# A change to a kernel

A Trainium2 kernel in Tile. Each change is traced through the code before it is run; then its result is given, and at the end why.

## The inputs

From the reference program:

~~~python
kernel_name = 'mk_adaln_d1_jaxref_r4_bd4b18'
~~~

The reference program's inputs, by name, type and shape:

~~~text
L0_attn_x: float32 [8, 1024, 256]
L0_attn_A: float32 [256, 256]
L0_attn_B: float32 [256, 256]
L0_attn_C: float32 [256, 256]
L0_attn_gamma: float32 [256]
L0_attn_beta: float32 [256]
L0_ffn_wf: float32 [256, 256]
L0_ffn_uf: float32 [256, 256]
L0_ffn_bf: float32 [256]
L0_ffn_wi: float32 [256, 256]
L0_ffn_ui: float32 [256, 256]
L0_ffn_bi: float32 [256]
L0_ffn_wc: float32 [256, 256]
L0_ffn_uc: float32 [256, 256]
L0_ffn_bc: float32 [256]
L0_ffn_wo: float32 [256, 256]
L0_ffn_uo: float32 [256, 256]
L0_ffn_bo: float32 [256]
L0_ffn_in_c: float32 [256]
L0_c: float32 [8, 256]
L0_wmod: float32 [256, 1536]
~~~

## The kernel

This version passes the check below.

~~~python
from collections import deque
from contextlib import ExitStack
import concourse.bass as bass
import concourse.tile as tile
from concourse import mybir
from concourse.masks import make_identity
from concourse._compat import with_exitstack
F32 = mybir.dt.float32
I32 = mybir.dt.int32
AF = mybir.ActivationFunctionType
ALU = mybir.AluOpType
AX = mybir.AxisListType
PSUM = bass.MemoryType.PSUM
DRAM = bass.MemoryType.DRAM
P = 128
NB = 8
S = 1024
D = 256
KC = D // P
J = 16
L = S // J
WARM = 56
UNIT = 8
GROUP = 16
NGROUP = L // GROUP
TOL = 2.0 ** -20
EPS = 1e-5
IDLE = 3
FLOOR = 0.25
@with_exitstack
def adaln_kernel(
    ctx: ExitStack,
    tc: tile.TileContext,
    x: bass.AP,
    A: bass.AP,
    B: bass.AP,
    C: bass.AP,
    gamma: bass.AP,
    beta: bass.AP,
    wf: bass.AP,
    uf: bass.AP,
    bf: bass.AP,
    wi: bass.AP,
    ui: bass.AP,
    bi: bass.AP,
    wc: bass.AP,
    uc: bass.AP,
    bc: bass.AP,
    wo: bass.AP,
    uo: bass.AP,
    bo: bass.AP,
    in_c: bass.AP,
    c: bass.AP,
    wmod: bass.AP,
    out: bass.AP,
):
    nc = tc.nc
    ctx.enter_context(tc.manual_schedule())
    const = ctx.enter_context(tc.tile_pool(name="const", bufs=1))
    big = ctx.enter_context(tc.tile_pool(name="big", bufs=1))
    ld = ctx.enter_context(tc.tile_pool(name="ld", bufs=6))
    late = ctx.enter_context(tc.tile_pool(name="late", bufs=1))
    gates_p = ctx.enter_context(tc.tile_pool(name="gates_p", bufs=5))
    cpool = ctx.enter_context(tc.tile_pool(name="cpool", bufs=2))
    small = ctx.enter_context(tc.tile_pool(name="small", bufs=3))
    dram = ctx.enter_context(tc.tile_pool(name="dram", bufs=1, space=DRAM))
    psum = ctx.enter_context(tc.tile_pool(name="psum", bufs=3, space=PSUM))
    def bank(shape, name, tag="mm", bufs=3):
        n = 1
        for v in shape[1:]:
            n *= v
        t = psum.tile([P, 512], F32, tag=tag, name=name, bufs=bufs)[: shape[0], :n]
        if len(shape) == 3:
            t = t.rearrange("p (a b) -> p a b", a=shape[1])
        return t
    def rec_bank(wide=False):
        return bank([P, KC, NB * J], "rec", *(("mm", 3) if wide else ("rec", 2)))
    def load_tile(name):
        return ld.tile([P, 2, D], F32, tag="ld", name=name)
    T = big.tile([P, KC, NB, L * J], F32, name="T")
    H = big.tile([P, KC, NB, L * J], F32, name="H")
    E = big.tile([P, KC, NB, J + 1], F32, name="E")
    def at_step(s):
        return slice(s * J, (s + 1) * J)
    idle = gates_p.tile([P, 2, D], F32, tag="gate", name="idle")
    nc.vector.memset(idle[:, 0, :], 0.0)
    idle_ps = bank([P, D], "idle_ps", "rec", 2)
    def idle_mm():
        nc.tensor.matmul(idle_ps, idle[:, 0, :P], idle[:, 0, :], start=True, stop=True)
    for _ in range(IDLE):
        idle_mm()
    ident = const.tile([P, P], F32, name="ident")
    make_identity(nc, ident)
    mhalf = const.tile([P, 4], F32, name="mhalf")
    nc.gpsimd.memset(mhalf, -0.5)
    ones = const.tile([P, 1], F32, name="ones")
    nc.gpsimd.memset(ones, 1.0)
    nc.gpsimd.memset(E, 0.0)
    wT = {n: const.tile([P, KC, D], F32, name=f"{n}T") for n in
          ("A", "B", "C", "wf", "uf", "wi", "ui", "wc", "uc", "wo", "uo")}
    bias = {n: const.tile([P, KC], F32, name=f"{n}_col") for n in ("bf", "bi", "bc", "in_c")}
    first = {n: const.tile([P, KC], F32, name=f"{n}_first") for n in ("bf", "bi", "bc")}
    bo_bc = const.tile([P, D], F32, name="bo_bc")
    mods = const.tile([P, 4, NB], F32, name="mods")
    gg = const.tile([P, NB, D], F32, name="gg")
    gbeta = const.tile([P, NB, D], F32, name="gbeta")
    gb = const.tile([P, NB, D], F32, name="gb")
    scT = const.tile([P, KC, NB], F32, name="scT")
    scR = const.tile([P, KC, P], F32, name="scR")
    rows = dram.tile([3, NB * D], F32, name="rows")
    h1_rows = dram.tile([NB, S, D], F32, name="h1_rows")
    def unit_rows(t, b, u):
        return t[b].rearrange("(j s) d -> s j d", j=J)[u * UNIT : (u + 1) * UNIT]
    def by_step(t):
        return t.rearrange("b (j s) d -> (b j) s d", j=J)
    def x_place(u):
        spots = {2: (0, 2), 3: (0, 3), 4: (1, 3)}
        if u in (0, 1):
            return [gates_p.tile([P, 2, D], F32, tag="gate", name=f"x{u}") for _ in range(4)]
        if u in spots:
            k, pair = spots[u]
            t = H[:, k, :, pair * 2 * P : (pair + 1) * 2 * P]
        else:
            t = {5: gg, 6: gbeta, 7: gb}[u]
        return [t[:, :4, :], t[:, 4:, :]]
    def load_mod(col, queue):
        w = load_tile(f"wm_{col}")
        queue.dma_start(w, wmod[:, col * D : (col + 1) * D].rearrange("(k p) j -> p k j", p=P))
        return w
    def load_weight(src, name, queue):
        w = load_tile(f"{name}_nat")
        queue.dma_start(w, src.rearrange("(o p) i -> p o i", p=P))
        return w
    def silu_c():
        pair = load_tile("c_sb")
        c_sb, sig = pair[:NB, 0, :], pair[:NB, 1, :]
        nc.scalar.dma_start(c_sb, c)
        return c_sb, sig
    def silu_t(c_sb, sig):
        nc.scalar.activation(sig, c_sb, AF.Sigmoid)
        nc.vector.tensor_tensor(sig, c_sb, sig, ALU.mult)
        ps = bank([P, KC, NB], "scT_ps")
        for k in range(KC):
            nc.tensor.transpose(ps[:, k, :], sig[:, k * P : (k + 1) * P], ident[:NB, :NB])
        idle_mm()
        nc.vector.tensor_copy(
            scR.rearrange("p k (b j) -> p k b j", b=NB),
            ps.unsqueeze(3).to_broadcast([P, KC, NB, J]),
        )
        nc.scalar.copy(scT, ps)
    def mod_rows(w, i):
        ps = bank([P, D], f"row_ps_{i}", "gate")
        for k in range(KC):
            nc.tensor.matmul(ps, scR[:, k, :], w[:, k, :], start=(k == 0), stop=(k == KC - 1))
        if i == 0:
            nc.scalar.copy(row_mod[:, 0, :], ps)
        else:
            nc.scalar.add(row_mod[:, 1, :], ps, 1.0)
    def mod_cols(w, i, j0):
        ps = bank([P, 2, NB], f"mod_ps_{i}", "gate")
        for o in range(KC):
            for k in range(KC):
                nc.tensor.matmul(
                    ps[:, o, :], w[:, k, o * P : (o + 1) * P], scT[:, k, :],
                    start=(k == 0), stop=(k == KC - 1),
                )
            if o == KC - 1:
                dst = mods[:, j0 + 2 * i : j0 + 2 * i + 2, :]
                if i == 0:
                    nc.scalar.copy(dst, ps)
                else:
                    nc.scalar.add(dst, ps, 1.0)
            yield 4
    def gate_rows(wa, wb, gm):
        ps = bank([NB, 2, D], "gate_ps", "gate")
        for g, w in enumerate((wa, wb)):
            for k in range(KC):
                nc.tensor.matmul(
                    ps[:, g, :], scT[:, k, :], w[:, k, :], start=(k == 0), stop=(k == KC - 1)
                )
        sgn, mag = load_tile("sgn")[:NB, :, :], load_tile("mag")[:NB, :, :]
        nc.vector.tensor_scalar(sgn, ps, 0.0, 2.0, ALU.is_ge, ALU.mult)
        nc.vector.tensor_scalar(sgn, sgn, -1.0, None, ALU.add)
        yield
        nc.vector.tensor_tensor(mag, sgn, ps, ALU.mult)
        yield
        nc.vector.scalar_tensor_tensor(mag, mag, FLOOR, sgn, ALU.max, ALU.mult)
        yield
        for i in range(2):
            nc.vector.tensor_tensor(sgn[:, i, :], mag[:, 0, :], gm[:, i, :], ALU.mult)
        for i, src in enumerate((sgn[:, 0, :], sgn[:, 1, :], mag[:, 1, :])):
            nc.sync.dma_start(rows[i].rearrange("(b d) -> b d", b=NB), src)
    def spread(i):
        dst = (gbeta, gg, gb)[i]
        nc.sync.dma_start(dst.rearrange("p b d -> p (b d)"), rows[(1, 0, 2)[i]].partition_broadcast(P))
    def transposed(name, w, tag, copy=None):
        ps = bank([P, KC, D], f"{name}_ps", tag)
        for k in range(KC):
            for o in range(KC):
                nc.tensor.transpose(
                    ps[:, k, o * P : (o + 1) * P], w[:, o, k * P : (k + 1) * P], ident
                )
            if k == KC - 1:
                (copy or nc.scalar.copy)(wT[name], ps)
            yield 2
    def whole(parts):
        for _ in parts:
            pass
    def first_bias():
        for n, w in (("bf", "uf"), ("bi", "ui"), ("bc", "uc")):
            ps = bank([P, KC], f"{n}_ps", "gate")
            for m in range(KC):
                for k in range(KC):
                    nc.tensor.matmul(
                        ps[:, m : m + 1], wT[w][:, k, m * P : (m + 1) * P],
                        bias["in_c"][:, k : k + 1], start=(k == 0), stop=(k == KC - 1),
                    )
            for m in range(KC):
                nc.scalar.activation(
                    first[n][:, m : m + 1], ps[:, m : m + 1], AF.Identity,
                    bias=bias[n][:, m : m + 1],
                )
            yield 8
    def stats(dst, src, tag):
        st = small.tile([P, 6], F32, tag=f"st{tag}", name=f"st{tag}")
        nc.vector.bn_stats(st, src)
        nc.vector.bn_aggr(dst, st)
    def rstd_of(mv, n, tag):
        v = small.tile([P, n], F32, tag=f"v{tag}", name=f"v{tag}")
        nc.vector.tensor_scalar(v, mv[:, :, 1], EPS, None, ALU.add)
        r = small.tile([P, n], F32, tag=f"r{tag}", name=f"r{tag}", bufs=6)
        nc.gpsimd.tensor_tensor(r, v, mhalf[:, :n], ALU.pow)
        return r
    class FirstNorm:
        def __init__(self, keep=False):
            self.keep, self.tiles, self.ends, self.known, self.tp = keep, [], {}, {}, {}
        def load(self, s0, t):
            n = t.shape[1]
            nc.sync.dma_start(t, by_step(x)[:, s0 : s0 + n, :])
            self.tiles += [(s0 + q, t[:, q, :]) for q in range(n)]
            if self.keep:
                self.ends[s0 + n - 1] = (s0, t)
        def load_unit(self, u):
            for i, t in enumerate(x_place(u)):
                self.load(u * UNIT + i * t.shape[1], t)
        def measure(self, i):
            if i >= len(self.tiles):
                return
            n = 2 if i < 4 else 4
            if i % n == 0:
                self.mv = small.tile([P, 4, 2], F32, tag="mv1", name="mv1")[:, :n, :]
            stats(self.mv[:, i % n, :], self.tiles[i][1], "1")
            if i % n == n - 1:
                r = rstd_of(self.mv, n, "1")
                for q in range(n):
                    self.known[i - i % n + q] = (self.mv[:, q, 0:1], r[:, q : q + 1])
        def shift(self, i):
            if i >= len(self.tiles):
                return
            row, (m, r) = self.tiles[i][1], self.known.pop(i)
            nc.vector.scalar_tensor_tensor(
                row, row, m, row_mod[:, 1, :], ALU.subtract, ALU.mult
            )
            nc.vector.scalar_tensor_tensor(row, row, r, row_mod[:, 0, :], ALU.mult, ALU.add)
            if self.tiles[i][0] in self.ends:
                s0, t = self.ends[self.tiles[i][0]]
                nc.sync.dma_start(by_step(h1_rows)[:, s0 : s0 + t.shape[1], :], t)
        def turn(self, i):
            if i >= len(self.tiles):
                return
            tp = self.tp[i] = bank([P, KC, P], "tp1", "gate")
            for k in range(KC):
                nc.tensor.transpose(
                    tp[:, k, :], self.tiles[i][1][:, k * P : (k + 1) * P], ident
                )
        def place(self, i):
            if i in self.tp:
                nc.scalar.copy(T[:, :, :, at_step(self.tiles[i][0])], split(self.tp.pop(i)))
    def seed_b(s, wide=False):
        ps = rec_bank(wide)
        for k in range(KC):
            for m in range(KC):
                nc.tensor.matmul(
                    ps[:, m, :], wT["B"][:, k, m * P : (m + 1) * P], T[:, k, :, at_step(s)],
                    start=(k == 0 and m == 0), stop=False, skip_group_check=True,
                )
        return ps
    def seed_h(s):
        ps = rec_bank()
        nc.scalar.copy(split(ps), H[:, :, :, at_step(s)])
        return ps
    def split(ps):
        return ps.rearrange("p k (b j) -> p k b j", b=NB)
    def keep_b(ps, s):
        nc.scalar.copy(H[:, :, :, at_step(s)], split(ps))
    def add_a(ps, src):
        for k in range(KC):
            for m in range(KC):
                nc.tensor.matmul(
                    ps[:, m, :], wT["A"][:, k, m * P : (m + 1) * P], src[:, k, :, :],
                    start=False, stop=(k == KC - 1), skip_group_check=True,
                )
    starts, ends = E[:, :, :, 0:J], E[:, :, :, 1 : J + 1]
    class Sweep:
        def __init__(self, keep, direct=0):
            self.keep, self.direct, self.src, self.ps = keep, direct, starts, {}
        def seed(self, s):
            if s < L and s not in self.ps:
                self.ps[s] = seed_b(s) if s < self.direct else seed_h(s)
        def step(self, s):
            ps = self.ps.pop(s)
            add_a(ps, self.src)
            self.seed(s + 1)
            if self.keep:
                dst = H[:, :, :, at_step(s)]
            elif s == L - 1:
                dst = ends
            else:
                dst = split(load_tile("h")[:, :, : NB * J])
            nc.scalar.activation(dst, split(ps), AF.Tanh)
            self.src = dst
    class Behind:
        def __init__(self):
            self.xt, self.py, self.r3, self.po, self.pre, self.o = {}, {}, {}, {}, {}, {}
            self.ct, self.ut, self.h1 = {}, {}, {}
        def at(self, i):
            g, b = divmod(i, NB)
            return g, b, slice(g * 2 * P, (g + 1) * 2 * P)
        def load(self, i, pool=None):
            g, b, _ = self.at(i)
            for name, to, src in (("xt", self.xt, x), ("h1", self.h1, h1_rows)):
                if pool is None:
                    t = to[i] = load_tile(name)
                else:
                    t = to[i] = pool.tile([P, 2, D], F32, tag="gate", name=name)
                for q in range(2):
                    nc.sync.dma_start(t[:, q, :], unit_rows(src, b, 2 * g + q))
        def add_beta(self, i):
            g, b, _ = self.at(i)
            nc.gpsimd.tensor_tensor(
                self.xt[i], self.xt[i],
                gbeta[:, b, :].unsqueeze(1).to_broadcast([P, 2, D]), ALU.add,
            )
        def project(self, i, halves=(0, 1)):
            g, b, _ = self.at(i)
            py = bank([P, len(halves), D], "py")
            self.py[i, halves] = py
            for n, q in enumerate(halves):
                cq = slice((2 * g + q) * P, (2 * g + q + 1) * P)
                for k in range(KC):
                    nc.tensor.matmul(
                        py[:, n, :], H[:, k, b, cq], wT["C"][:, k, :],
                        start=(k == 0), stop=(k == KC - 1),
                    )
        def norms(self, i, halves=(0, 1)):
            g, b, cols = self.at(i)
            py, xt, h1 = self.py.pop((i, halves)), self.xt[i], self.h1[i]
            n = len(halves)
            nc.vector.tensor_tensor(py, py, h1[:, halves[0] : halves[0] + n, :], ALU.add)
            mv = small.tile([P, 2, 2], F32, tag="mv2", name="mv2")[:, :n, :]
            for m in range(n):
                stats(mv[:, m, :], py[:, m, :], "2")
            r = rstd_of(mv, n, "2")
            for m, q in enumerate(halves):
                nc.vector.scalar_tensor_tensor(
                    T[:, q, b, cols], py[:, m, :], mv[:, m, 0:1], gg[:, b, :],
                    ALU.subtract, ALU.mult,
                )
            mv3 = small.tile([P, 2, 2], F32, tag="mv3", name="mv3")[:, :n, :]
            for m, q in enumerate(halves):
                row = xt[:, q, :] if halves == (0,) else H[:, q, b, cols]
                nc.vector.scalar_tensor_tensor(
                    row, T[:, q, b, cols], r[:, m : m + 1], xt[:, q, :], ALU.mult, ALU.add
                )
                stats(mv3[:, m, :], row, "3")
            r3 = rstd_of(mv3, n, "3")
            nmr = small.tile([P, 2], F32, tag="nmr", name="nmr", bufs=6)[:, :n]
            for m, q in enumerate(halves):
                nc.vector.tensor_scalar(
                    nmr[:, m : m + 1], mv3[:, m, 0:1], r3[:, m : m + 1], -1.0, ALU.mult, ALU.mult
                )
                self.r3[i, q] = (nmr[:, m : m + 1], r3[:, m : m + 1])
        def second_rows(self, i):
            g, b, cols = self.at(i)
            for q in range(2):
                nmr, r3 = self.r3.pop((i, q))
                nc.scalar.activation(
                    T[:, q, b, cols], H[:, q, b, cols], AF.Identity, bias=nmr, scale=r3
                )
        def second(self, i):
            g, b, cols = self.at(i)
            tp = bank([P, KC, 2 * P], "tp2")
            for q in range(2):
                for k in range(KC):
                    nc.tensor.transpose(
                        tp[:, k, q * P : (q + 1) * P],
                        T[:, q, b, g * 2 * P + k * P : g * 2 * P + (k + 1) * P], ident,
                    )
            for k in range(KC):
                nc.scalar.activation(
                    T[:, k, b, cols], tp[:, k, :], AF.Identity,
                    bias=mods[:, k, b : b + 1], scale=mods[:, 2 + k, b : b + 1],
                )
        names = (("i", "wi", "ui", "bi", AF.Sigmoid), ("g", "wc", "uc", "bc", AF.Tanh),
                 ("f", "wf", "uf", "bf", AF.Sigmoid))
        def gates_x(self, i, which):
            g, b, cols = self.at(i)
            for n, w, u, bs, func in (self.names[q] for q in which):
                pre = self.pre[i, n] = bank([P, KC, 2 * P], f"p{n}", "gate")
                for m in range(KC):
                    for k in range(KC):
                        nc.tensor.matmul(
                            pre[:, m, :], wT[w][:, k, m * P : (m + 1) * P], T[:, k, b, cols],
                            start=(m == 0 and k == 0), stop=(b == 0 and k == KC - 1),
                            skip_group_check=True,
                        )
        def gates_c(self, i):
            g, b, cols = self.at(i)
            if b == 0:
                self.ct[g] = cpool.tile([P, KC, 2 * P], F32, tag="c", name="ct")
            ct, act = self.ct[g], {}
            for n, w, u, bs, func in self.names:
                pre = self.pre.pop((i, n))
                if b > 0:
                    for m in range(KC):
                        for k in range(KC):
                            nc.tensor.matmul(
                                pre[:, m, :], wT[u][:, k, m * P : (m + 1) * P], ct[:, k, :],
                                start=False, stop=True, skip_group_check=True,
                            )
                act[n] = gates_p.tile([P, KC, 2 * P], F32, tag="gate", name=f"g{n}")
                col = (first if b == 0 else bias)[bs]
                for m in range(KC):
                    nc.scalar.activation(
                        act[n][:, m, :], pre[:, m, :], func, bias=col[:, m : m + 1]
                    )
            nc.gpsimd.tensor_tensor(act["i"], act["i"], act["g"], ALU.mult)
            if b == 0:
                for m in range(KC):
                    nc.vector.scalar_tensor_tensor(
                        ct[:, m, :], act["f"][:, m, :], bias["in_c"][:, m : m + 1],
                        act["i"][:, m, :], ALU.mult, ALU.add,
                    )
            else:
                nc.vector.tensor_tensor(act["f"], act["f"], ct, ALU.mult)
                nc.vector.tensor_tensor(ct, act["f"], act["i"], ALU.add)
        def last_c(self, g):
            ct = self.ct.pop(g)
            pu = bank([P, 2, D], "pu")
            for q in range(2):
                for k in range(KC):
                    nc.tensor.matmul(
                        pu[:, q, :], ct[:, k, q * P : (q + 1) * P], wT["uo"][:, k, :],
                        start=(k == 0), stop=(k == KC - 1),
                    )
            ut = self.ut[g] = late.tile([P, 2, D], F32, tag="ut", name="ut")
            nc.vector.tensor_tensor(ut, pu, bo_bc.unsqueeze(1).to_broadcast([P, 2, D]), ALU.add)
        def out_mm(self, i, tag="mm", split=False):
            g, b, cols = self.at(i)
            po = None
            for q in range(2):
                cq = slice((2 * g + q) * P, (2 * g + q + 1) * P)
                if po is None or split:
                    po = bank([P, 2, D], "po", tag if q == 0 else "mm")
                self.po[i, q] = po
                for k in range(KC):
                    nc.tensor.matmul(
                        po[:, q, :], T[:, k, b, cq], wT["wo"][:, k, :],
                        start=(k == 0), stop=(k == KC - 1),
                    )
        def out_add(self, i):
            g, b, cols = self.at(i)
            po = [self.po.pop((i, q)) for q in range(2)]
            o = self.o[i] = load_tile("o")
            for q in range(2) if po[0] is not po[1] else [slice(0, 2)]:
                src = po[0] if po[0] is po[1] else po[q]
                nc.vector.tensor_tensor(o[:, q], src[:, q], self.ut[g][:, q], ALU.add)
                nc.scalar.activation(o[:, q], o[:, q], AF.Tanh)
        def out_tail(self, i):
            g, b, cols = self.at(i)
            o = self.o.pop(i)
            last = i == NGROUP * NB - 1
            for q in range(2) if last else [slice(0, 2)]:
                row = gb[:, b, :]
                if not last:
                    row = row.unsqueeze(1).to_broadcast([P, 2, D])
                nc.vector.tensor_tensor(o[:, q], o[:, q], row, ALU.mult)
                add = nc.vector if last else nc.gpsimd
                add.tensor_tensor(H[:, q, b, cols], H[:, q, b, cols], o[:, q], ALU.add)
                for h in (q,) if last else range(2):
                    queue = nc.scalar if last and h else nc.sync
                    queue.dma_start(unit_rows(out, b, 2 * g + h), H[:, h, b, cols])
        def run(self, sweep=None, make=None, compare=None):
            n = NGROUP * NB
            lag = 3
            steps = deque(range(GROUP, L)) if sweep is not None else ()
            checks = []
            def step():
                if steps:
                    s = steps.popleft()
                    sweep.step(s)
                    if s == L - 1:
                        checks.append(compare())
            def have(i):
                return 0 <= i < n
            if sweep is None:
                self.load(0)
                self.add_beta(0)
            for t in range(n + lag + NB + 2):
                j, o = t - lag, t - lag - NB
                for check in checks:
                    next(check, None)
                later = have(t + 1) and (sweep is None or t + 1 >= lag)
                if later:
                    self.load(t + 1)
                if have(j):
                    self.gates_c(j)
                early = sweep is not None and t < lag
                if not early:
                    if have(t):
                        self.project(t)
                    step()
                else:
                    step()
                    self.project(t, (1,))
                    nc.gpsimd.tensor_copy(H[:, 0, self.at(t)[1], self.at(t)[2]], self.xt[t][:, 0, :])
                    self.norms(t, (1,))
                    step()
                    make(6 if t < lag - 1 else 99)
                    if have(j + 1):
                        self.gates_x(j + 1, (0,))
                    step()
                    if have(t - 1):
                        self.second_rows(t - 1)
                    make(6)
                    if have(j + 1):
                        self.gates_x(j + 1, (1,))
                    step()
                    if have(t - 1):
                        self.second(t - 1)
                    make(4)
                if have(j + 1):
                    self.gates_x(j + 1, (2,) if early else (0, 1, 2))
                if have(t) and not early:
                    self.norms(t)
                wait = j >= 0 and j % NB == 0
                if have(t - 1) and not early:
                    self.second_rows(t - 1)
                    if not wait:
                        self.second(t - 1)
                last = t == n + lag - 1
                if have(o):
                    if t < n + lag:
                        self.out_mm(o)
                    if wait and have(t - 1):
                        self.second(t - 1)
                    self.out_add(o)
                elif wait and have(t - 1):
                    self.second(t - 1)
                if last:
                    self.out_mm(o + 1, "gate")
                if have(j) and j % NB == NB - 1:
                    self.last_c(j // NB)
                if have(o + 1) and t >= n + lag - 1:
                    if not last:
                        self.out_mm(o + 1, "gate" if t % 2 else "mm", split=o + 2 == n)
                if have(o - 1):
                    self.out_tail(o - 1)
                if later:
                    self.add_beta(t + 1)
                if not early:
                    step()
    c_sb, sig = silu_c()
    norm = FirstNorm(True)
    x1 = x_place(1)
    wm = [load_mod(0, nc.sync), load_mod(1, nc.scalar)]
    norm.load(UNIT, x1[0])
    nat = {"B": load_weight(B, "B", nc.sync)}
    norm.load(UNIT + 2, x1[1])
    nat["A"] = load_weight(A, "A", nc.sync)
    for q in range(2, 4):
        norm.load(UNIT + 2 * q, x1[q])
    for u in range(2, UNIT):
        norm.load_unit(u)
    silu_t(c_sb, sig)
    row_mod = late.tile([P, 2, D], F32, tag="ut", name="row_mod")
    for i in range(2):
        norm.measure(i)
    for i in range(2):
        mod_rows(wm[i], i)
    for n in ("B", "A"):
        whole(transposed(n, nat[n], "mm"))
    for i in range(2):
        norm.shift(i)
        norm.measure(2 + i)
        norm.turn(i)
        norm.place(i)
    norm.measure(4)
    norm.measure(5)
    def gate_tables():
        wa, wb = load_mod(2, nc.sync), load_mod(5, nc.sync)
        gm = load_tile("gm")[:NB, :, :]
        nc.sync.dma_start(gm[:, 0, :], gamma.partition_broadcast(NB))
        nc.sync.dma_start(gm[:, 1, :], beta.partition_broadcast(NB))
        nc.sync.dma_start(bo_bc, bo.partition_broadcast(P))
        for n, v in (("bf", bf), ("bi", bi), ("bc", bc), ("in_c", in_c)):
            nc.sync.dma_start(bias[n], v.rearrange("(k p) -> p k", p=P))
        yield
        yield
        for _ in gate_rows(wa, wb, gm):
            yield
    def weights():
        todo = [("C", C), ("wi", wi), ("wc", wc), ("wf", wf), (3, None), (4, None),
                ("ui", ui), ("uc", uc), ("uf", uf), (None, None), ("wo", wo), ("uo", uo)]
        ahead, done = deque(), 0
        def fetch():
            while todo and len(ahead) < 4:
                n, w = todo.pop(0)
                if n is None:
                    ahead.append((n, None))
                elif w is None:
                    ahead.append((n, load_mod(n, nc.sync)))
                else:
                    ahead.append((n, load_weight(w, n, nc.sync)))
        fetch()
        yield 0
        while ahead:
            n, w = ahead.popleft()
            done += 1
            if n is None:
                parts = first_bias()
            elif n in (3, 4):
                parts = mod_cols(w, n - 3, 0)
            else:
                parts = transposed(
                    n, w, "gate", nc.scalar.copy
                )
            yield from parts
            fetch()
    def make(records):
        while records > 0:
            n = next(made, None)
            if n is None:
                return
            records -= n
    tables, made = gate_tables(), weights()
    def ahead(i):
        norm.shift(i + 4)
        norm.measure(i + 8)
    ps = {}
    for i in range(2):
        s = L - WARM + i
        ps[s] = seed_b(s, True)
        if i == 0:
            src = H[:, :, :, at_step(0)]
            nc.scalar.activation(src, split(ps[s]), AF.Tanh)
        keep_b(ps[s], s)
        norm.shift(i + 2)
        norm.measure(i + 6)
        if i == 0:
            norm.turn(2)
    sweep = Sweep(True, direct=L - WARM)
    for s in range(L - WARM, L):
        m = s - (L - WARM)
        cur = ps.pop(s)
        if m == 2 * UNIT:
            norm.load_unit(0)
        if m > 0:
            add_a(cur, src)
            src = ends if s == L - 1 else H[:, :, :, at_step(s % (L - WARM))]
            nc.scalar.activation(src, split(cur), AF.Tanh)
        norm.turn(m + 3)
        if m == 0:
            norm.place(2)
        norm.place(m + 3)
        ahead(m)
        if s + 2 < L:
            ps[s + 2] = seed_b(s + 2, True)
            keep_b(ps[s + 2], s + 2)
        else:
            sweep.seed(s + 2 - L)
        if s >= 33 and s % 3 == 0:
            next(tables, None)
    for _ in tables:
        pass
    behind = Behind()
    for s in range(GROUP):
        sweep.step(s)
        norm.turn(WARM + 3 + s)
        norm.place(WARM + 3 + s)
        ahead(WARM + s)
        if s == 0:
            next(made)
        if s == 5:
            behind.load(0, gates_p)
            behind.load(1, gates_p)
            behind.add_beta(0)
            behind.add_beta(1)
        if s == 1:
            for i in range(3):
                spread(i)
        if s == UNIT - 1:
            make(4)
        if s >= UNIT:
            if s in (8, 10, 12):
                behind.project(s // 2 - 4, (0,))
                behind.norms(s // 2 - 4, (0,))
            else:
                make(6)
        if s == 9:
            behind.load(2)
            behind.add_beta(2)
    flag = const.tile([1, 1], I32, name="flag")
    def compare():
        diff, near = load_tile("diff"), load_tile("near")
        diff, near = (
            t.rearrange("p k d -> p (k d)")[:, : KC * NB * J].rearrange("p (a j) -> p a j", j=J)
            for t in (diff, near)
        )
        nc.vector.tensor_tensor(
            diff, H[:, :, :, at_step(L - 1)].rearrange("p k b j -> p (k b) j"),
            E[:, :, :, 1:].rearrange("p k b j -> p (k b) j"), ALU.subtract,
        )
        nc.vector.tensor_scalar(near, diff, TOL, None, ALU.is_le)
        nc.vector.scalar_tensor_tensor(near, diff, -TOL, near, ALU.is_ge, ALU.mult)
        count = small.tile([P, 1], F32, tag="count", name="count")
        nc.vector.tensor_reduce(count, near, AX.XY, ALU.add)
        yield
        total = bank([1, 1], "total")
        nc.tensor.matmul(total, count, ones, start=True, stop=True)
        nc.vector.tensor_scalar(flag, total, float(P * KC * NB * J), None, ALU.not_equal)
    behind.run(sweep, make, compare)
    again = nc.values_load(flag[0:1, 0:1], min_val=0, max_val=1)
    with tc.If(again != 0):
        row_mod = late.tile([P, 2, D], F32, tag="ut", name="row_mod")
        for i in range(2):
            mod_rows(load_mod(i, nc.sync), i)
        for u in range(L // UNIT):
            redo = FirstNorm()
            for q in range(0, UNIT, 2):
                redo.load(u * UNIT + q, load_tile("xs"))
            for i in range(UNIT):
                redo.measure(i)
            for i in range(UNIT):
                redo.shift(i)
                redo.turn(i)
                redo.place(i)
            for s in range(u * UNIT, (u + 1) * UNIT):
                keep_b(seed_b(s), s)
        for keep in (False, True):
            with tc.For_i(0, 1 if keep else J - 1, 1):
                again_sweep = Sweep(keep)
                again_sweep.seed(0)
                for s in range(L):
                    again_sweep.step(s)
        Behind().run()
_INS = ['L0_attn_x', 'L0_attn_A', 'L0_attn_B', 'L0_attn_C', 'L0_attn_gamma', 'L0_attn_beta',
        'L0_ffn_wf', 'L0_ffn_uf', 'L0_ffn_bf', 'L0_ffn_wi', 'L0_ffn_ui', 'L0_ffn_bi',
        'L0_ffn_wc', 'L0_ffn_uc', 'L0_ffn_bc', 'L0_ffn_wo', 'L0_ffn_uo', 'L0_ffn_bo',
        'L0_ffn_in_c', 'L0_c', 'L0_wmod']
_OUTS = [((NB, S, D), 'float32')]
def kernel(**inputs):
    import numpy as _np
    import concourse.bacc as _bacc
    import concourse.tile as _tile
    from concourse import mybir as _mybir
    from concourse.bass_utils import run_bass_kernel_spmd as _run
    nc = _bacc.Bacc("TRN2", target_bir_lowering=False, num_devices=1)
    arrays, args = {}, []
    for name in _INS:
        a = _np.ascontiguousarray(inputs[name])
        arrays[f"in_{name}_dram"] = a
        args.append(nc.dram_tensor(f"in_{name}_dram", a.shape, _mybir.dt.from_np(a.dtype), kind="ExternalInput").ap())
    for i, (shape, dtype) in enumerate(_OUTS):
        dt = _mybir.dt.from_np(_np.dtype(dtype))
        args.append(nc.dram_tensor(f"out_{i}_dram", shape, dt, kind="ExternalOutput").ap())
    with _tile.TileContext(nc) as tc:
        adaln_kernel(tc, *args)
    r = _run(nc, [arrays], core_ids=[0])
    got = tuple(r.results[0][f"out_{i}_dram"] for i in range(len(_OUTS)))
    return got[0]
~~~

## The check

Each version is built for the chip and then run in the instruction-level simulator with its race detector on. The run must end, and the outputs must be finite and agree with the reference within bounds. A version can fail by a data race, a semaphore race, a deadlock, NaN or inf, wrong values, a read of memory that it has not written, or a refusal by the build. The simulator fills memory that was never written with NaN and refuses most reads of bytes that still belong to an earlier tile. Tile gives a tile its slot at its first write; tiles of one tag take their slots in the order in which the code first writes them, while other ready work may be reordered; a deadlock over slots is found when the kernel is built.

## Change 1, to the kernel above

~~~diff
--- before.py
+++ after.py
@@ -246,9 +246,9 @@
         def measure(self, i):
             if i >= len(self.tiles):
                 return
-            n = 2 if i < 4 else 4
+            n = 2 if i < UNIT else 4
             if i % n == 0:
-                self.mv = small.tile([P, 4, 2], F32, tag="mv1", name="mv1")[:, :n, :]
+                self.mv = small.tile([P, 4, 2], F32, tag="mv1", name="mv1", bufs=6)[:, :n, :]
             stats(self.mv[:, i % n, :], self.tiles[i][1], "1")
             if i % n == n - 1:
                 r = rstd_of(self.mv, n, "1")
@@ -595,8 +595,6 @@
         norm.measure(2 + i)
         norm.turn(i)
         norm.place(i)
-    norm.measure(4)
-    norm.measure(5)
     def gate_tables():
         wa, wb = load_mod(2, nc.sync), load_mod(5, nc.sync)
         gm = load_tile("gm")[:NB, :, :]
@@ -654,9 +652,12 @@
         if i == 0:
             src = H[:, :, :, at_step(0)]
             nc.scalar.activation(src, split(ps[s]), AF.Tanh)
+        if i == 1:
+            norm.place(2)
         keep_b(ps[s], s)
         norm.shift(i + 2)
-        norm.measure(i + 6)
+        norm.measure(2 * i + 4)
+        norm.measure(2 * i + 5)
         if i == 0:
             norm.turn(2)
     sweep = Sweep(True, direct=L - WARM)
@@ -670,8 +671,6 @@
             src = ends if s == L - 1 else H[:, :, :, at_step(s % (L - WARM))]
             nc.scalar.activation(src, split(cur), AF.Tanh)
         norm.turn(m + 3)
-        if m == 0:
-            norm.place(2)
         norm.place(m + 3)
         ahead(m)
         if s + 2 < L:
~~~

### Trace

1. Hunks, in order.
 - `measure`: group size 2 for i < 8 (was i < 4), and tag mv1 gets bufs=6 (pool default was 3).
 - The calls `norm.measure(4)` and `norm.measure(5)` leave the preamble.
 - Seeding loop: `norm.place(2)` is added at i == 1 before `keep_b`, and `measure(i + 6)` becomes `measure(2*i+4)`, `measure(2*i+5)`.
 - Warm loop: `norm.place(2)` at m == 0 goes.
 - Touched: mv1, v1, r1, the gate PSUM tag, T step 10.

2. Is every statistic known before its shift?
 - Preamble: measure 0,1 closes group {0,1}; shift 0, measure 2, shift 1, measure 3 closes {2,3}.
 - Seeding i=0: shift(2), measure 4,5 closes {4,5}. i=1: shift(3), measure 6,7 closes {6,7}.
 - Warm m=0: `ahead(0)` runs shift(4), measure(8). m=3: shift(7), measure(11) closes {8..11}. m=4: shift(8) finds it.
 - Middle, m=16: shift(20), measure(24); {20..23} closed at m=15.
 - Last: `ahead(WARM+s)` at s=0 does shift(60), and {60..63} closed with measure(63) at m=55. Every `known.pop` succeeds.

3. Are the indices right at n=2? For i=5, `i - i % n + q` gives 4 and 5, and `mv[:, 1, :]` lies inside the [P,2,2] slice. `rstd_of` reads two variances and `mhalf[:, :2]`, both written. i=8 has 8 % 4 = 0, so the first group of four allocates a new mv. No column is read unwritten.

4. Do the mv1 slots cycle in the main path? Groups {0,1},{2,3},{4,5},{6,7},{8..11},{12..15} take six slots. The seventh opens at measure(16), m=8, long after shift(1). The old reader and new writer are both VectorE, in program order, with Tile adding waits. r1 also has 6 slots; pow at measure(19) replaces {0,1}, already shifted. v1 has 3, freed by earlier GpSimd pows.

5. Fallback branch: `redo.measure(i)` runs for all eight before any shift. That is now four groups live at once instead of three. Would three mv1 slots block? They would, since shift(0) comes after measure(7). Six slots hold four; r1's six hold four too. In the next unit, reused slots belong to rows whose shifts came earlier. The four xs tiles fit in six ld slots. No cycle over slots.

6. Is `place(2)` early enough and not too early? `turn(2)` at i=0 fills `self.tp[2]` after shift(2). At i=1 the place pops it, so `if i in self.tp` is true. It writes T at step `tiles[2][0]` = 10, since loads begin at UNIT=8. First reader: `seed_b(10)` at m=0, later. `seed_b(9)` reads T step 9, from place(1). Thus the data reaches its reader.

7. Gate banks: turn(2) uses one of three gate slots, now released before turn(3) rather than after. TensorE queue: seed_b(8), turn(2), seed_b(9), turn(3). ScalarE's place(2) waits for turn(2), which needs shift(2) on VectorE, which needs {2,3} and x1[1]. None waits on a later ScalarE operation. `keep_b(9)` now comes after it on ScalarE, and seed_b(10) takes the third mm slot. No circular wait; PSUM total unchanged at 3+2+3 = 8 banks.

8. SBUF space in bytes per partition, each tile rounded up to 32.
 - big: 65536·2 + 1088 = 132160.
 - ld 12288, late 2048, gates_p 10240, cpool 4096: 28672.
 - const: wT 22528, gg/gbeta/gb 24576, ident 512, mhalf and ones 64, bias 128, first 96, bo_bc 1024, mods 128, scT 64, scR 1024, flag 32: 50176.
 - small: st 288, mv1 192, mv2/mv3 192, v 288, r 576, nmr 192, count 96: 1824.
 - Total 212832. The Trainium skill's SBUF page gives 224 − 16, about 208 KiB = 212992. It just fits; growth is 96. Any further reserved constants are not printed, so some doubt stays.

9. Moved measures: tiles 4..7 are in x1[2], x1[3], loaded by `norm.load` before the preamble. Measure 4 precedes shift(4), so it reads raw x. Statistics read the intended rows.

10. Weighing: order, indices and slots close. The riskiest new access is the fourth live mv1 group in the redo loop, closed by bufs=6; the thinnest margin is SBUF, close to the stated limit. The forecast is a pass.

Verdict before the run: it passes the check (chance of passing: 84 in 100).

### Result

The version passed the check. It also gave the right result on a Trainium2 chip.

## Why change 1 passed

A near version deadlocked:

~~~text
DeadlockException: Deadlock detected!
Tile xs_5592 (needed by I-5593, InstDMACopy from kernel.py::239) is waiting for a slot of tag 'ld' of pool 'ld' (bufs=6); all of that tag's slots are held by xs_5440, xs_5442, xs_5444, xs_5446, xs_5588, xs_5590.
Tile mv1_5481 (needed by I-5484, InstBNStatsAggregate from kernel.py::227) is waiting for a slot of tag 'mv1' (without tag= or offset=, a tile's tag is its name) of pool 'small' (bufs=3); all of that tag's slots are held by mv1_5448, mv1_5459, mv1_5470.
If the tiles on a line above must be live at the same time, raise bufs= for their tag or give some of them another tag.
  line 776, in kernel: with _tile.TileContext(nc) as tc:
~~~

From that version to this one:

~~~diff
--- before.py
+++ after.py
@@ -249,5 +249,5 @@
             n = 2 if i < UNIT else 4
             if i % n == 0:
-                self.mv = small.tile([P, 4, 2], F32, tag="mv1", name="mv1")[:, :n, :]
+                self.mv = small.tile([P, 4, 2], F32, tag="mv1", name="mv1", bufs=6)[:, :n, :]
             stats(self.mv[:, i % n, :], self.tiles[i][1], "1")
             if i % n == n - 1:
~~~

The weakest place is the fallback branch. It runs `redo.measure(i)` for all eight rows of a unit before the first `redo.shift(i)`. With `n = 2 if i < UNIT else 4` those rows form four groups: {0,1}, {2,3}, {4,5} and {6,7}. The passing kernel formed three, {0,1}, {2,3} and {4..7}, which the pool default of 3 just covered.

Each `mv1` tile stays live because `self.known` hands its mean column to `shift`. `shift(0)` stands after `measure(7)` in the code. `bufs=6` on `mv1` holds all four groups.

The near version lacks only that argument. Its message shows `mv1_5448`, `mv1_5459` and `mv1_5470` holding the three slots while `mv1_5481` waits. That is the fourth group asking for a slot that only a later shift can free. The line about `xs_5592` is likely a consequence: the four tiles `xs_5440` to `xs_5446` await their shifts, and `xs_5588` and `xs_5590`, likely the next unit's loads, fill the other two of six `ld` slots.

The deciding rule is slot release against the written order, which `tc.manual_schedule()` fixes on VectorE; the slots' part comes from the stated check and the message.

The trace in hindsight. The forecast was right. Step 5 decided it: it counted four live `mv1` groups in the redo loop against three before, said that three slots would block, and named the shift after `measure(7)`. The near version's message confirms that count. The result settles step 8's doubt about unseen reserved constants: the build accepted a sum of 212832 bytes. The pass on the chip agrees with the moved `place(2)` of steps 6 and 7. Whether the fallback branch itself executed on the chip is not shown.

To carry over. When a change splits a statistics group into smaller ones, count the groups live at once in every caller, the rarely taken fallback included, against the tag's `bufs`. Here a caller that measures all rows before shifting any needs one slot per group.
